# A change to a kernel

A Trainium2 kernel in raw Bass. Each change is traced through the code before it is run; then its result is given, and at the end why.

## The inputs

The reference program's inputs, by name, type and shape:

~~~text
x: float32 [12500, 64]
src: int32 [212500]
dst: int32 [212500]
edge_attr_64: float32 [212500, 64]
L0_gnn_W: float32 [64]
L1_gnn_W1_l: float32 [128, 64]
L1_gnn_b1: float32 [128]
L1_gnn_W1_r: float32 [128, 64]
L1_gnn_W2_l: float32 [64, 128]
L1_gnn_b2: float32 [64]
L1_gnn_W2_r: float32 [64, 128]
L2_gnn_W_fc: float32 [64, 64]
L2_gnn_W_fcr: float32 [64, 64]
L2_gnn_loop_W: float32 [64, 64]
L3_gnn_W: float32 [64, 64]
L3_gnn_b: float32 [64]
~~~

## The kernel

This version passes the check below. Parts that the changes do not touch are left out, as marked.

~~~python
import numpy as np
import concourse.bass as bass
from concourse import mybir
from contextlib import ExitStack
P = 128
N, F, E, HID = 12500, 64, 212500, 128
T = -(-N // P)
CH = 8
GE = CH * P
G = -(-E // GE)
SLOTS = 4
SG = 8
G2 = G // 2
B7 = 7
UT = 2 * B7
TURNS = T // UT
NBAT = T // B7
BL = 12
SB = BL * P
AT = (0, 1, 2, 4, 5)
NS = len(AT)
STEPS = NS * NBAT
HL = STEPS * SB
LEAD = HL - G2 * GE
F1, F3 = F + 1, 3 * F
D3 = 3 * F1
TW = D3 + 1
XR = 4
OHB = 4
BIG = 3.0e38
KC = 2048
LK = 11
NK = 18
KL = KC // P
FIRST = 128
PAD = 16383
BURST = 11
SEG = 4
GPK = KC // GE
GP = G // GPK
FLAT = 16512
RING, OHOT, BIGB = SLOTS * CH * TW * 2, OHB * GE * 2, 17408 * 4
WLAST = (P - 1) * 2
assert G % (2 * SG) == 0 and T % UT == 0 and 0 < LEAD and NS * SB * NBAT >= G2 * GE
assert E <= KC * P and G * GE <= KC * P and N < PAD and KC == 1 << LK and KC * P == 1 << NK
def gnn_kernel(nc, x, first_dst, dst_blk, dst_cols, src_cols, src_keys, dst_keys, ea2, w0, w1, b1, w2, b2, wfcr, wfc,
# ... lines 47 to 49 left out
    ALU = mybir.AluOpType
    ACT = mybir.ActivationFunctionType
    AX = mybir.AxisListType
    ds = bass.ds
    ctx = ExitStack()
    with ctx:
        def sb(name, shape, dt=fp32):
            return ctx.enter_context(nc.sbuf_tensor(name, shape, dt))
        def sem(name):
            return ctx.enter_context(nc.semaphore(name))
        def dram(name, shape, dt=fp32):
            return nc.dram_tensor(name, shape, dt, kind="Internal").ap()
# ... lines 62 to 73 left out
        ohf = ohs[:, 0:CH * P * 4].bitcast(fp32).rearrange("p (k e) -> p k e", k=CH)
        def part(at, n):
            return flat[:, RING + OHOT + at * 4:RING + OHOT + (at + n) * 4].bitcast(fp32)
        xs = sb("xs", [P, T, F])
        hk = sb("hk", [P, T, F])
        dcol = sb("dcol", [P, G * CH])
        idx = sb("idx", [P, G * CH], i32)
        dinv = sb("dinv", [P, T])
        has = sb("has", [P, T])
        nhas = sb("nhas", [P, T])
# ... lines 84 to 109 left out
        agg, cen, sq, hrow, lin = [batch[:, a * B7 * F:b * B7 * F].rearrange("p (t c) -> p t c", t=B7)
                                   for a, b in ((0, 3), (3, 4), (4, 5), (5, 6), (6, 8))]
# ... lines 112 to 126 left out
        scol = part(4 * KC, G * CH)
# ... lines 128 to 138 left out
        pair = ctx.enter_context(nc.psum_tensor("pair", [P, 2 * 512], fp32))
        bank = [pair[:, 0:512], pair[:, 512:1024]]
        fixed = ctx.enter_context(nc.psum_tensor("fixed", [P, 512], fp32))
        wide = ctx.enter_context(nc.psum_tensor("wide", [P, 3 * 512], fp32))
        flip = [ctx.enter_context(nc.psum_tensor(f"flip{i}", [P, 512], fp32))[:, :] for i in range(2)]
# ... lines 144 to 152 left out
        def sems(p, names):
            return {n: sem(f"{n}_{p}") for n in names.split()}
# ... lines 155 to 169 left out
        NIN = 15
        NCONST = 12 + NK - LK
        NB = BL // 2
        ND = 6
        U1 = NS * NB + ND
        U2, U4 = 4, 3
        N0, N1, N2, N3, N4 = 11, 7, 10, 15, 4
        def settle(eng):
            eng.sem_inc(s_settled, 1)
        def load_last(eng, table, t):
            return eng.value_load(lasts[table][0:1, ds(t, 1)], min_val=0, max_val=G - 1)
        def visits(eng, t, a, b, visit):
            visit(a, a + t, True)
            with eng.If(a < b):
                with eng.Fori(a, b) as g:
                    visit(g + 1, g + t + 1, False)
        def seven(tile, m, a=0, b=F):
            return tile[:, ds(m * B7, B7), a:b]
        def each(col, n=F):
            return col.unsqueeze(2).to_broadcast([P, B7, n])
        marks = {}
# ... lines 191 to 200 left out
        def _(pool):
# ... lines 202 to 221 left out
            for p in range(5):
                s = q[p]
                rows_at = landed[p // 3]
                pool.wait_ge(s_tab[p], 16 if p == 0 else 16 * NBAT)
                for g in range(G):
                    slot, st = g % SLOTS, g // SG % 2
# ... lines 228 to 239 left out
        def _(sp):
# ... lines 241 to 253 left out
            def load_stage(n, of):
                sp.dma_start(stage[:, n % 2, :], of[:, n * SG * CH:(n + 1) * SG * CH]).then_inc(staged[n % 2], 16)
            def load_ex(g):
                half, at = (0, g) if g < G2 else (1, G - 1 - g)
                sp.dma_start(exr[:, g % XR, :, 0:2 * F],
                             ex_d[half, LEAD + at * GE:LEAD + (at + 1) * GE, :].rearrange("(k p) c -> p k c", p=P)
                             ).then_inc(exl[g % XR], 16)
            sp.wait_ge(s_in, 16 * NIN)
            load_stage(0, idx)
            load_stage(1, idx)
            NL = G // SG
            for p in range(5):
# ... lines 266 to 275 left out
                for g in range(G):
# ... lines 277 to 281 left out
                    if g % SG == SG - 1:
                        n = g // SG + 2
                        if n < NL:
                            load_stage(n, sidx if p == 4 else idx)
                        elif p < 4:
                            load_stage(n - NL, sidx if p == 3 else idx)
                    if p == 3 and g + XR - 1 < G:
                        if g >= 1:
                            sp.wait_ge(s["ex_free"], g)
# ... lines 291 to 293 left out
        def _(dve):
            steps = [0]
            def link(ins):
                steps[0] += 1
                ins.then_inc(s_prep, 1)
                dve.wait_ge(s_prep, steps[0])
                return steps[0]
            V = nc.vector
            dve.wait_ge(s_const, NCONST)
            dve.wait_ge(s_in, 16 * NIN)
            def over(col):
                return col[:, :].unsqueeze(2).to_broadcast([P, T, F])
            xc = hk[:, :, :]
            link(V.tensor_reduce(has[:, :], xs[:, :, :], AX.X, ALU.add))
            link(V.tensor_scalar(has[:, :], has[:, :], 1.0 / F, None, ALU.mult))
            link(V.tensor_tensor(xc, xs[:, :, :], over(has), ALU.subtract))
            link(V.tensor_tensor(h0, xc, xc, ALU.mult))
            marks["var"] = link(V.tensor_reduce(dinv[:, :], h0, AX.X, ALU.add))
            link(V.tensor_copy(dcol[:, :], dst_i))
            link(V.tensor_copy(g0f[:, :], g0i[:, :]))
            for a in range(GPK):
                marks["below"] = link(V.tensor_scalar(below[:, a, :], thr[0:GP, :], g0f[:, a:a + 1], None, ALU.is_gt))
            dve.wait_ge(s_sq, 1)
            link(V.reciprocal(dinv[:, :], nhas[:, :]))
            link(V.tensor_tensor(xc, xc, over(dinv), ALU.mult))
            link(V.scalar_tensor_tensor(h0, xc, 0.0, w0s[:, :].unsqueeze(1).to_broadcast([P, T, F]), ALU.max, ALU.mult))
            link(V.memset(tb0[:, :, F:F1], 1.0))
            link(V.memset(tb0[:, :, F1 + F:TW:F1], 0.0))
# ... lines 322 to 328 left out
            link(V.memset(lasts[1][0:1, 0:1], 0))
            link(V.tensor_scalar(lasts[0][0:1, 1:T + 1], wide[0:1, 0:T], 1.0, -1.0, ALU.max, ALU.add))
            dve.sem_inc(s_last, 1)
            dve.wait_ge(s_din, 16)
            link(V.tensor_tensor(gate_b[:, :, 0:SB + 1], dst_b[:, :, 1:SB + 2], dst_b[:, :, 0:SB + 1], ALU.is_equal))
            marks["gate"] = link(V.tensor_scalar(gate_b[:, :, 0:SB + 1], gate_b[:, :, 0:SB + 1], -1.0, BIG, ALU.add, ALU.mult))
            dve.wait_ge(s_wz, 1)
            marks["end"] = link(V.tensor_copy(wzu[:, F:2 * F], flip[0][0:F, 0:F]))
            bv = bits.rearrange("p (b j) -> p b j", j=P)
            link(V.tensor_tensor(bv, bv, ident[:, :].unsqueeze(1).to_broadcast([P, NK - LK, P]), ALU.mult))
            link(V.tensor_reduce(sg[:, :], bv, AX.X, ALU.add))
            link(V.tensor_copy(sgm[:, 0:1], sg[:, 0:1]))
            link(V.tensor_copy(sgm[:, NK - LK:NK - LK + 1], sg[:, NK - LK - 1:NK - LK]))
            link(V.tensor_tensor(sgm[:, 1:NK - LK], sg[:, 0:NK - LK - 1], sg[:, 1:NK - LK], ALU.mult))
            dve.wait_ge(s_tab[0], 16)
            link(V.memset(pm[1], 0.0))
            def iotas(s, t, a, n):
                settle(dve)
                V.tensor_scalar(fixed[:, 0:n * P], iota[:, 0:n * P], tpos[:, ds(t, 1)], None, ALU.add).then_inc(s["step"], 1)
            def build(s, a, col):
                base = fixed[:, a % 4 * P:(a % 4 + 1) * P].unsqueeze(1).to_broadcast([P, CH, P])
                def visit(g, v, first):
                    dve.wait_ge(s["oh_free"], v + 1)
                    V.tensor_tensor(ohb[:, ds(v % OHB, 1), :, :].rearrange("p o k e -> p (o k) e"), base,
                                    col[:, ds(g * CH, CH)].unsqueeze(2).to_broadcast([P, CH, P]),
                                    ALU.is_equal).then_inc(s["oh_ready"], 1)
                return visit
            def three(terms):
                return terms.rearrange("p (a c) -> p c a", a=3)
            def column(c, t0):
                return c[:, ds(t0, B7)]
            def chain(s, base, n, ins):
                ins.then_inc(s["step"], 1)
                dve.wait_ge(s["step"], base + n)
            def norm(s, base, n, m, xv, o):
                chain(s, base, n + 1, V.tensor_reduce(mean7[:, :], xv, AX.X, ALU.add))
                settle(dve)
                chain(s, base, n + 2, V.scalar_tensor_tensor(cen[:, :, :], each(mean7[:, :]), -1.0 / F, xv, ALU.mult, ALU.add))
                chain(s, base, n + 3, V.tensor_tensor(sq[:, :, :], cen[:, :, :], cen[:, :, :], ALU.mult))
                settle(dve)
                V.tensor_reduce(var7[:, :], sq[:, :, :], AX.X, ALU.add).then_inc(s["var"], 1)
                dve.wait_ge(s["root"], m + 1)
                settle(dve)
                chain(s, base, n + 4, V.reciprocal(rs7[:, :], sd7[:, :]))
                settle(dve)
                chain(s, base, n + 5, V.scalar_tensor_tensor(o, cen[:, :, :], 0.0, each(rs7[:, :]), ALU.max, ALU.mult))
            def split(s, base, n, hv, to, w):
                settle(dve)
                chain(s, base, n + 1, V.tensor_copy(to[:, :, 0:F], hv))
                chain(s, base, n + 2, V.tensor_tensor(cen[:, :, :], hv, to[:, :, 0:F], ALU.subtract))
                settle(dve)
                chain(s, base, n + 3, V.tensor_copy(to[:, :, w:w + F], cen[:, :, :]))
                chain(s, base, n + 4, V.tensor_tensor(to[:, :, 2 * w:2 * w + F], cen[:, :, :], to[:, :, w:w + F], ALU.subtract))
            def sums_out(s, t, a, width):
                dve.wait_ge(s["sums_ready"], t + 1)
                settle(dve)
                V.tensor_reduce(agg[:, a % B7, 0:width // 3], three(bank[a % 2][:, 0:width]), AX.X, ALU.add).then_inc(
                    s["sums_used"], 1)
            s = q[0]
            with dve.Fori(0, TURNS) as i:
                ga = load_last(dve, 0, i * UT)
                for a in range(UT):
                    t, hb, a7 = i * UT + a, a // B7, a % B7
                    at = i * (2 * N0 + 4) + hb * N0 + a // 4
                    if a % 4 == 0:
                        iotas(s, t, a, min(4, UT - a))
                        dve.wait_ge(s["step"], at + 1)
                    if a7 in AT:
                        n = hb * NS + AT.index(a7)
                        st, h = i * (2 * NS) + n, n % 2
                        dve.wait_ge(f_ld[h], i * (48 * NS) + 48 * (n // 2 + 1))
                        dve.wait_ge(f_st[h], i * (16 * NS) + 16 * (n // 2))
                        dve.wait_ge(f_mm, st + 1)
                        dve.wait_ge(f_scan, st)
                        V.tensor_tensor_scan(pm[h], gate[h], eh, pm[1 - h][:, SB - 1:SB], ALU.add, ALU.max).then_inc(f_scan, 1)
                    gb = load_last(dve, 0, t + 1)
                    visits(dve, t, ga, gb, build(s, a, dcol))
                    sums_out(s, t, a, D3)
                    ga = gb
                    if a7 == B7 - 1:
                        m = i * 2 + hb
                        base = at + 1
                        dve.wait_ge(s["sums_used"], t + 3)
                        settle(dve)
                        chain(s, base, 1, V.tensor_copy(column(has, t - 6), agg[:, :, F:F1].rearrange("p b o -> p (b o)")))
                        chain(s, base, 2, V.tensor_tensor(seven(xs, m), seven(xs, m), agg[:, :, 0:F], ALU.add))
                        settle(dve)
                        norm(s, base, 2, m, seven(xs, m), seven(hk, m))
                        dve.wait_ge(s_tab[1], i * 32 + 16 * hb)
                        split(s, base, 7, seven(hk, m), tr, F)
            link(V.tensor_scalar(dinv[:, :], has[:, :], 1.0, None, ALU.max))
            link(V.reciprocal(dinv[:, :], dinv[:, :]))
            link(V.tensor_scalar(has[:, :], has[:, :], 1.0, None, ALU.min))
            link(V.tensor_scalar(nhas[:, :], has[:, :], -1.0, 1.0, ALU.mult, ALU.add))
            s1 = q[1]
            dve.wait_ge(s_carry, 32)
            with dve.Fori(0, TURNS) as i:
                ga = load_last(dve, 0, i * UT)
                for a in range(UT):
                    t, hb, a7 = i * UT + a, a // B7, a % B7
                    at = i * (2 * N1 + 4) + hb * N1 + a // 4
                    if a % 4 == 0:
                        iotas(s1, t, a, min(4, UT - a))
                        dve.wait_ge(s1["step"], at + 1)
                    if a7 in AT:
                        n = hb * NS + AT.index(a7)
                        st, h = i * (2 * NS) + n, n % 2
                        dve.wait_ge(b_ld[h], i * (64 * NS) + 64 * (n // 2 + 1))
                        dve.wait_ge(b_carry, st)
                        dve.wait_ge(b_xe, st)
                        V.tensor_tensor_scan(mx[:, ::-1], gate[h][:, ::-1], pm[h][:, ::-1],
                                             carry[:, :], ALU.add, ALU.max).then_inc(b_scan, 1)
                        dve.wait_ge(b_scan, st + 1)
                        V.tensor_copy(carry[:, :], mx[:, 0:1]).then_inc(b_carry, 1)
                    gb = load_last(dve, 0, t + 1)
                    visits(dve, t, ga, gb, build(s1, a, dcol))
                    if a7 in AT:
                        dve.wait_ge(b_mm, st + 1)
                        V.tensor_tensor(pm[h], eh, mx, ALU.subtract).then_inc(b_sub, 1)
                    sums_out(s1, t, a, F3)
                    ga = gb
                    if a7 in AT:
                        dve.wait_ge(b_ex, st + 1)
                        dve.wait_ge(s1["flip_full"], i * (2 * U1) + (hb * U1 + AT.index(a7) * NB))
                        V.tensor_tensor(xe, eh, pm[h], ALU.mult).then_inc(b_xe, 1)
                    if a7 == B7 - 1:
                        m = i * 2 + hb
                        base = at + 1
                        done = i * (2 * U1) + (hb + 1) * U1
                        dve.wait_ge(s1["sums_used"], t + 3)
                        chain(s1, base, 1, V.tensor_tensor(cat[:, :, 0:F], agg[:, :, 0:F], each(column(dinv, t - 6)), ALU.mult))
                        settle(dve)
                        V.tensor_copy(cat[:, :, F:2 * F], seven(hk, m)).then_inc(s1["cat"], 1)
                        chain(s1, base, 2, V.tensor_tensor(seven(xs, m), seven(xs, m),
                                                           b2s[:, :].unsqueeze(1).to_broadcast([P, B7, F]), ALU.add))
                        dve.wait_ge(s1["flip_free"], done + 2)
                        chain(s1, base, 3, V.tensor_tensor(seven(xs, m), seven(xs, m), lin[:, :, F:2 * F], ALU.add))
                        dve.wait_ge(s_tab[2], i * 32 + 16 * hb)
                        split(s1, base, 3, lin[:, :, 0:F], tr, F)
            s2 = q[2]
            ksteps = [0]
            loads = [0]
            turned = {j: bursts[j][1][0][0] - LK for j in range(len(bursts)) if bursts[j][0] == "turned"}
            def kstep(ins):
                ksteps[0] += 1
                ins.then_inc(k_step, 1)
            def pairs(n, m, d):
                x, y = keys[n % 2], keys[1 - n % 2]
                if m <= LK and d == m - 1:
                    xv, yv = [a.rearrange("p (u e) -> p u e", e=2 << d) for a in (x, y)]
                    lo, up = slice(0, 1 << d), slice((2 << d) - 1, (1 << d) - 1, -1)
                    ends = [(a[:, :, lo], a[:, :, up]) for a in (xv, yv)]
                else:
                    xv, yv = [a.rearrange("p (u v w) -> p u v w", v=2, w=1 << d) for a in (x, y)]
                    ends = [(a[:, :, 0, :], a[:, :, 1, :]) for a in (xv, yv)]
                (x0, x1), (y0, y1) = ends
                dve.wait_ge(k_step, ksteps[0])
                kstep(V.tensor_tensor(y0, x0, x1, ALU.min))
                kstep(V.tensor_tensor(y1, x0, x1, ALU.max))
            def flip_signs(n, b):
                dve.wait_ge(k_step, ksteps[0])
                kstep(V.tensor_scalar(keys[1 - n % 2], keys[n % 2], sgm[:, b:b + 1], None, ALU.mult))
            def burst(j, n):
                kind, rounds = bursts[j]
                if j == 0:
                    dve.wait_ge(k_in, 32)
                    k16 = keys[1].bitcast(i16)
                    kstep(V.tensor_scalar(k16[:, 1::2], src_k, float(FIRST), None, ALU.add))
                    kstep(V.tensor_copy(k16[:, 0::2], dst_k))
                    flip_signs(1, 0)
                    n = 0
                if kind != "inner":
                    loads[0] += 1
                    dve.wait_ge(k_load, 16 * loads[0])
                    n += 1
                for m, d in rounds:
                    pairs(n, m, d)
                    n += 1
                if j + 1 in turned:
                    flip_signs(n, turned[j + 1])
                    n += 1
                if j in saves:
                    marks["sorted", j] = (ksteps[0], n)
                return n
            def listed(n):
                k16 = keys[n % 2].bitcast(i16)
                dve.wait_ge(k_step, ksteps[0])
                kstep(V.tensor_scalar(src_f, k16[:, 1::2], float(-FIRST), None, ALU.add))
                kstep(V.tensor_copy(dst_f, k16[:, 0::2]))
                dve.wait_ge(k_step, ksteps[0])
                for a in range(GPK):
                    kstep(V.tensor_scalar(below[:, a, :], thr[0:GP, :], src_f[0:GP, a * GE:a * GE + 1], None, ALU.is_gt))
                marks["listed"] = ksteps[0]
            swaps, c2 = 0, 0
            ga = load_last(dve, 0, 0)
            for t in range(T):
                m, a7 = t // B7, t % B7
                if t % 4 == 0:
                    iotas(s2, t, t, min(4, T - t))
                    c2 += 1
                    dve.wait_ge(s2["step"], c2)
                gb = load_last(dve, 0, t + 1)
                visits(dve, t, ga, gb, build(s2, t, dcol))
                sums_out(s2, t, t, F3)
                ga = gb
                if a7 == B7 - 1:
                    dve.wait_ge(s2["sums_used"], t + 3)
                    chain(s2, c2, 1, V.tensor_tensor(sq[:, :, :], agg[:, :, 0:F], each(column(dinv, t - 6)), ALU.mult))
                    chain(s2, c2, 2, V.tensor_tensor(seven(xs, m), seven(xs, m), sq[:, :, :], ALU.add))
                    settle(dve)
                    norm(s2, c2, 2, m, seven(xs, m), hrow[:, :, :])
                    dve.sem_inc(s2["cat"], 1)
                    dve.wait_ge(s2["flip_free"], U2 * (m + 1) + 2)
                    chain(s2, c2, 8, V.tensor_tensor(cen[:, :, :], lin[:, :, F:2 * F], each(column(has, t - 6)), ALU.mult))
                    chain(s2, c2, 9, V.tensor_tensor(sq[:, :, :], lin[:, :, 0:F], each(column(nhas, t - 6)), ALU.mult))
                    chain(s2, c2, 10, V.tensor_tensor(seven(hk, m), cen[:, :, :], sq[:, :, :], ALU.add))
                    c2 += N2
                    marks["tail", m] = c2
                if t % SEG == SEG - 1 and t // SEG < len(bursts):
                    swaps = burst(t // SEG, swaps)
                    if t // SEG == len(bursts) - 1:
                        listed(swaps)
            dve.wait_ge(k_cp, 8)
            V.tensor_copy(sidx, dst_t).then_inc(k_idx, 1)
            dve.wait_ge(s_cnt, 2)
            link(V.tensor_scalar(lasts[1][0:1, 1:T + 1], wide[0:1, 0:T], 1.0, -1.0, ALU.max, ALU.add))
            dve.sem_inc(s_last, 1)
            s3 = q[3]
            def product(g):
                dve.wait_ge(s3["rows_ready"], g + 1)
                V.tensor_tensor(exr[:, ds(g % XR, 1), :, 2 * F:F3].rearrange("p o k c -> p (o k) c"),
                                exr[:, ds(g % XR, 1), :, 0:F].rearrange("p o k c -> p (o k) c"),
                                ring3[:, ds(g % SLOTS, 1), :, :].rearrange("p o k c -> p (o k) c"),
                                ALU.mult).then_inc(s3["slots_free"], 1)
            def build_f(a):
                base = fixed[:, a % 4 * P:(a % 4 + 1) * P].unsqueeze(1).to_broadcast([P, CH // 2, P])
                def visit(g, v, first):
                    if not first:
                        product(g)
                    for half in range(2):
                        k = half * (CH // 2)
                        dve.wait_ge(s3["oh_free"], v * 2 + (half + 1))
                        V.tensor_tensor(ohf[:, k:k + CH // 2, :], base,
                                        dcol[:, ds(g * CH + k, CH // 2)].unsqueeze(2).to_broadcast([P, CH // 2, P]),
                                        ALU.is_equal).then_inc(s3["oh_ready"], 1)
                return visit
            product(0)
            with dve.Fori(0, TURNS) as i:
                ga = load_last(dve, 0, i * UT)
                for a in range(UT):
                    t, hb, a7 = i * UT + a, a // B7, a % B7
                    at = i * (2 * N3 + 4) + hb * N3 + a // 4
                    if a % 4 == 0:
                        iotas(s3, t, a, min(4, UT - a))
                        dve.wait_ge(s3["step"], at + 1)
                    gb = load_last(dve, 0, t + 1)
                    visits(dve, t, ga, gb, build_f(a))
                    dve.wait_ge(s3["sums_ready"], t + 1)
                    settle(dve)
                    V.tensor_copy(agg[:, a7, :], bank[a % 2][:, 0:F3]).then_inc(s3["sums_used"], 1)
                    ga = gb
                    if a7 == B7 - 1:
                        m = i * 2 + hb
                        base = at + 1
                        dve.wait_ge(s3["sums_used"], t + 3)
                        chain(s3, base, 1, V.tensor_scalar(sq[:, :, :], agg[:, :, 0:F], 0.5, None, ALU.max))
                        settle(dve)
                        chain(s3, base, 2, V.reciprocal(hrow[:, :, :], sq[:, :, :]))
                        chain(s3, base, 3, V.tensor_tensor(cen[:, :, :], agg[:, :, F:2 * F], agg[:, :, 2 * F:F3], ALU.add))
                        chain(s3, base, 4, V.tensor_tensor(sq[:, :, :], cen[:, :, :], hrow[:, :, :], ALU.mult))
                        chain(s3, base, 5, V.tensor_tensor(cen[:, :, :], sq[:, :, :], seven(hk, m), ALU.add))
                        settle(dve)
                        chain(s3, base, 6, V.scalar_tensor_tensor(seven(xs, m), cen[:, :, :], 0.0, seven(xs, m), ALU.max, ALU.add))
                        settle(dve)
                        norm(s3, base, 6, m, seven(xs, m), hrow[:, :, :])
                        dve.wait_ge(s_tab[4], i * 32 + 16 * hb)
                        split(s3, base, 11, hrow[:, :, :], tw, F1)
            s4 = q[4]
            dve.wait_ge(s_last, 2)
            with dve.Fori(0, TURNS) as i:
                ga = load_last(dve, 1, i * UT)
                for a in range(UT):
                    t, hb, a7 = i * UT + a, a // B7, a % B7
                    at = i * (2 * N4 + 4) + hb * N4 + a // 4
                    if a % 4 == 0:
                        iotas(s4, t, a, min(4, UT - a))
                        dve.wait_ge(s4["step"], at + 1)
                    gb = load_last(dve, 1, t + 1)
                    visits(dve, t, ga, gb, build(s4, a, scol))
                    sums_out(s4, t, a, D3)
                    ga = gb
                    if a7 == B7 - 1:
                        m = i * 2 + hb
                        base = at + 1
                        dve.wait_ge(s4["sums_used"], t + 3)
                        chain(s4, base, 1, V.tensor_scalar(mean7[:, :], agg[:, :, F:F1].rearrange("p b o -> p (b o)"),
                                                           1.0, None, ALU.max))
                        settle(dve)
                        chain(s4, base, 2, V.reciprocal(rs7[:, :], mean7[:, :]))
                        dve.wait_ge(s4["flip_free"], i * (2 * U4) + (hb + 1) * U4 + 2)
                        chain(s4, base, 3, V.tensor_tensor(cen[:, :, :], lin[:, :, 0:F], each(rs7[:, :]), ALU.mult))
                        chain(s4, base, 4, V.tensor_tensor(seven(xs, m), seven(xs, m), cen[:, :, :], ALU.add))
        @block.scalar
        def _(act):
            S = nc.scalar
            act.dma_start(dst_b, dst_blk).then_inc(s_din, 16)
            act.wait_ge(s_const, NCONST)
            act.wait_ge(s_prep, marks["var"])
            S.activation(nhas[:, :], dinv[:, :], ACT.Sqrt, bias=epsc[:, :], scale=1.0 / F).then_inc(s_sq, 1)
            act.wait_ge(s_prep, marks["tab"])
            act.dma_start(tables[0].rearrange("(t p) c -> p t c", p=P), tb0).then_inc(s_tab[0], 16)
# ... lines 640 to 646 left out
            def load_gate(sm, h, e0):
                act.dma_start(gate[h][0:F, :], gate_d[0, e0:e0 + SB].partition_broadcast(F)).then_inc(sm, 16)
                act.dma_start(gate[h][F:P, :], gate_d[1, e0:e0 + SB].partition_broadcast(F)).then_inc(sm, 16)
            def load_f(st):
                act.dma_start(ea[st % 2], ea2[:, st * SB:(st + 1) * SB]).then_inc(f_ld[st % 2], 16)
                load_gate(f_ld[st % 2], st % 2, st * SB)
            def load_b(st):
                h, b = st % 2, STEPS - 1 - st
                act.dma_start(ea[h], ea2[:, b * SB:(b + 1) * SB]).then_inc(b_ld[h], 16)
                act.dma_start(pm[h], pm_d[b:b + 1, :, :].rearrange("o p e -> (o p) e")).then_inc(b_ld[h], 16)
                load_gate(b_ld[h], h, b * SB + 1)
            def root(s, m):
                act.wait_ge(s["var"], m + 1)
                S.activation(sd7[:, :], var7[:, :], ACT.Sqrt, bias=epsc[:, :], scale=1.0 / F).then_inc(s["root"], 1)
            def rows_of(p, m, width):
                return tables[p][m * B7 * P:(m + 1) * B7 * P, 0:width].rearrange("(t p) c -> p t c", p=P)
            s = q[0]
            load_f(0)
            for m in range(NBAT):
# ... lines 666 to 672 left out
                root(s, m)
                act.wait_ge(s["step"], m // 2 * (2 * N0 + 4) + (m % 2 + 1) * N0 + (2 + m % 2 * 2))
                act.dma_start(rows_of(1, m, F3), tr[:, :, :]).then_inc(s_tab[1], 16)
            act.dma_start(carry[0:F, :], pm[1][F:P, SB - 1:SB]).then_inc(s_carry, 16)
            act.dma_start(carry[F:P, :], pm[1][0:F, SB - 1:SB]).then_inc(s_carry, 16)
# ... lines 678 to 682 left out
            for m in range(NBAT):
# ... lines 684 to 711 left out
                for c, (a, n) in enumerate(((0, 4), (4, 3))):
                    act.wait_ge(s1["flip_full"], u0 + c + 5)
                    S.activation(lin[:, a:a + n, :].rearrange("p b j -> p (b j)"), flip[(u0 + c) % 2][:, 0:n * P],
                                 ACT.Copy).then_inc(s1["flip_free"], 1)
                act.wait_ge(s1["step"], m // 2 * (2 * N1 + 4) + (m % 2 + 1) * N1 + (2 + m % 2 * 2))
                act.dma_start(rows_of(2, m, F3), tr[:, :, :]).then_inc(s_tab[2], 16)
            s2 = q[2]
            for t in range(T):
                m = t // B7
                if t % B7 == B7 - 1:
                    root(s2, m)
                    for c, (a, n) in enumerate(((0, 4), (4, 3))):
                        act.wait_ge(s2["flip_full"], m * U2 + c + 1)
                        S.activation(hT[0:F, a * P:(a + n) * P], flip[c][0:F, 0:n * P],
                                     ACT.Copy).then_inc(s2["flip_free"], 1)
                    act.wait_ge(s_tab[3], 16 * m)
                    for c, (a, n) in enumerate(((0, 4), (4, 3))):
                        act.wait_ge(s2["flip_full"], m * U2 + c + 3)
                        S.activation(lin[:, a:a + n, :].rearrange("p b j -> p (b j)"), flip[c][:, 0:n * P],
                                     ACT.Copy).then_inc(s2["flip_free"], 1)
                    act.wait_ge(s2["flip_free"], U2 * (m + 1) + 2)
                    act.dma_start(rows_of(3, m, F), lin[:, :, 0:F]).then_inc(s_tab[3], 16)
                    act.wait_ge(s2["step"], marks["tail", m])
                j = t // SEG
                if t % SEG == SEG - 1 and j in saves:
# ... lines 737 to 750 left out
            for m in range(NBAT):
                root(s3, m)
                act.wait_ge(s3["step"], m // 2 * (2 * N3 + 4) + (m % 2 + 1) * N3 + (2 + m % 2 * 2))
                act.dma_start(rows_of(4, m, TW), tw[:, :, :]).then_inc(s_tab[4], 16)
            s4 = q[4]
            for m in range(NBAT):
                for c, (a, n) in enumerate(((0, 4), (4, 3))):
                    act.wait_ge(s4["flip_full"], m * U4 + c + 1)
                    S.activation(hT[0:F1, a * P:(a + n) * P], flip[(m * U4 + c) % 2][0:F1, 0:n * P],
                                 ACT.Copy).then_inc(s4["flip_free"], 1)
                act.wait_ge(s4["flip_full"], m * U4 + 3)
                S.activation(lin[:, :, 0:F], flip[(m * U4 + 2) % 2][:, 0:B7 * F].rearrange("p (b c) -> p b c", c=F),
                             ACT.Copy).then_inc(s4["flip_free"], 1)
                act.wait_ge(s4["step"], m // 2 * (2 * N4 + 4) + (m % 2 + 1) * N4 + (2 + m % 2 * 2))
                act.dma_start(out[:, m * B7:(m + 1) * B7, :], xs[:, m * B7:(m + 1) * B7, :]).then_inc(s_out, 16)
        @block.tensor
        def _(pe):
            M = nc.tensor.matmul
            TP = nc.tensor.transpose
# ... lines 770 to 776 left out
            def summing(s, a, width):
                def visit(g, v, first):
                    at_row = [g % SLOTS * (CH * TW * 2) + k * (TW * 2) for k in range(CH)]
                    at_one = [v % OHB * (GE * 2) + (RING + k * P * 2) for k in range(CH)]
                    pe.compute_val(at_row[0] + FLAT)
                    pe.wait_ge(s["rows_ready"], g + 1)
                    pe.compute_val(at_one[0] + (FLAT + WLAST))
                    pe.wait_ge(s["oh_ready"], v + 1)
                    for k in range(1, CH):
                        pe.compute_val(at_row[k] + FLAT)
# ... lines 787 to 794 left out
                return visit
            def credit(s, hots):
                pe.sem_inc(s["oh_free"], hots)
                pe.sem_inc(s["sums_used"], 2)
            def features(h):
                for c in range(3):
                    mm = M(wide[:, c * 512:(c + 1) * 512], wbd[:, :], ea[h][:, c * 512:(c + 1) * 512], start=True, stop=True)
                return mm
            def tile_sums(p, i, a, ga, table, visit):
                t = i * UT + a
                pe.wait_ge(q[p]["sums_used"], t + 1)
                settle(pe)
                gb = load_last(pe, table, t + 1)
                visits(pe, t, ga, gb, visit)
                width = D3 if p in (0, 4) else F3
                M(bank[a % 2][:, 0:width], zb[:, 0:P], zb[:, 0:width], start=False, stop=True).then_inc(q[p]["sums_ready"], 1)
                return gb
# ... lines 812 to 880 left out
            with pe.Fori(0, TURNS) as i:
                ga = load_last(pe, 0, i * UT)
                for a in range(UT):
                    hb = a // B7
                    ga = tile_sums(2, i, a, ga, 0, summing(s2, a, F3))
                    if a % B7 == B7 - 1:
                        pe.wait_ge(s2["cat"], i * 2 + hb + 1)
                        for c, (b, n) in enumerate(((0, 4), (4, 3))):
                            settle(pe)
                            pe.wait_ge(s2["flip_free"], i * (2 * U2) + (hb * U2 + c + 1))
                            settle(pe)
                            for k in range(n):
                                mm = TP(flip[c][0:F, k * P:(k + 1) * P], hrow[:, b + k, :], ident[:, :])
                            mm.then_inc(s2["flip_full"], 1)
                        for c, (b, n) in enumerate(((0, 4), (4, 3))):
                            pe.wait_ge(s2["flip_free"], i * (2 * U2) + (hb * U2 + c + 3))
                            settle(pe)
                            for k in range(n):
                                mm = M(flip[c][:, k * P:(k + 1) * P], hT[0:F, (b + k) * P:(b + k + 1) * P], wzu[:, :],
                                       start=True, stop=True)
                            mm.then_inc(s2["flip_full"], 1)
            pe.wait_ge(k_step, marks["listed"])
            for j in range(8):
# ... lines 904 to 916 left out
            def summing_f(a):
                def visit(g, v, first):
                    pe.wait_ge(s3["slots_free"], g + 1)
                    for k in range(CH):
                        if k % (CH // 2) == 0:
                            pe.wait_ge(s3["oh_ready"], v * 2 + (k // (CH // 2) + 1))
                        mm = M(bank[a % 2][:, 0:F3], ohf[:, k, :], exr[:, ds(g % XR, 1), k, :].rearrange("p o c -> p (o c)"),
                               start=first and k == 0, stop=False)
                        if k == 0 and not first:
                            mm.then_inc(s3["ex_free"], 1)
                        if k % (CH // 2) == CH // 2 - 1:
                            mm.then_inc(s3["oh_free"], 1)
                return visit
            with pe.Fori(0, TURNS) as i:
# ... lines 931 to 937 left out
            with pe.Fori(0, TURNS) as i:
                ga = load_last(pe, 1, i * UT)
                for a in range(UT):
                    hb = a // B7
                    ga = tile_sums(4, i, a, ga, 1, summing(s4, a, D3))
                    if a % B7 == B7 - 1:
                        u0 = hb * U4
                        pe.wait_ge(s4["sums_used"], i * UT + (a + 3))
                        for c, (b, n) in enumerate(((0, 4), (4, 3))):
                            settle(pe)
                            pe.wait_ge(s4["flip_free"], i * (2 * U4) + (u0 + c + 1))
                            settle(pe)
                            for k in range(n):
                                mm = TP(flip[(u0 + c) % 2][0:F1, k * P:(k + 1) * P], agg[:, b + k, 0:F1], ident[:, :])
                            mm.then_inc(s4["flip_full"], 1)
                        pe.wait_ge(s4["flip_free"], i * (2 * U4) + (u0 + 4))
                        settle(pe)
                        for k in range(B7):
                            mm = M(flip[u0 % 2][:, k * F:(k + 1) * F], hT[0:F1, k * P:(k + 1) * P], w3s[:, :],
                                   start=True, stop=True)
                        mm.then_inc(s4["flip_full"], 1)
def kernel(**inputs):
    import concourse.bacc as bacc
# ... lines 961 to 975 left out
    def cols(v):
        v = v.reshape(G, GE)
        v = np.concatenate([v[:G2], v[G2:, ::-1]]).reshape(G * CH, P)
        return v.T
# ... lines 980 to 1007 left out
    for name, v in arrays.items():
        arrays[name] = np.ascontiguousarray(v)
        args[name] = nc.dram_tensor(f"in_{name}", v.shape, mybir.dt.from_np(v.dtype), kind="ExternalInput").ap()
    out = nc.dram_tensor("out", (P, T, F), mybir.dt.float32, kind="ExternalOutput").ap()
# ... lines 1012 to 1015 left out
~~~

## The check

Each version is built for the chip and then run in the instruction-level simulator with its race detector on. The run must end, and the outputs must be finite and agree with the reference within bounds. A version can fail by a data race, a semaphore race, a deadlock, NaN or inf, wrong values, a read of memory that it has not written, or a refusal by the build. The simulator fills memory that was never written with NaN and refuses most reads of bytes that still belong to an earlier tile. The race detector takes semaphore waits and drains, with what follows from them, as order. Queue order serves between TensorE's matmuls and transposes, except in the row-tile case below; on another engine it does not order a compute instruction's write after an earlier compute instruction's read, whatever the distance. It also counts as data races, when nothing orders them, two engines on one PSUM bank and 32-partition quadrant, reads included; two matmuls from different row tiles of one tiling mode into one bank and quadrant; and two Pool instructions in which different Q7 cores both read or both write the same 16 partitions, the cores being counted from each operand's start partition. A wait on an engine's compute instruction covers its earlier compute instructions. Most reads of SBUF or PSUM bytes last written under another tensor's name are refused, padding included.

## Change 1, to the kernel above

~~~diff
--- before.py
+++ after.py
@@ -342,7 +342,9 @@
             link(V.tensor_tensor(sgm[:, 1:NK - LK], sg[:, 0:NK - LK - 1], sg[:, 1:NK - LK], ALU.mult))
             dve.wait_ge(s_tab[0], 16)
             link(V.memset(pm[1], 0.0))
-            def iotas(s, t, a, n):
+            def iotas(s, t, a, n, built=None):
+                if built is not None:
+                    dve.wait_ge(s["oh_ready"], built)
                 settle(dve)
                 V.tensor_scalar(fixed[:, 0:n * P], iota[:, 0:n * P], tpos[:, ds(t, 1)], None, ALU.add).then_inc(s["step"], 1)
             def build(s, a, col):
@@ -384,15 +386,20 @@
                 settle(dve)
                 V.tensor_reduce(agg[:, a % B7, 0:width // 3], three(bank[a % 2][:, 0:width]), AX.X, ALU.add).then_inc(
                     s["sums_used"], 1)
+            def hots(s, chain_steps, i, a, ga, table, visit, per=1):
+                t = i * UT + a
+                if a % 4 == 0:
+                    iotas(s, t, a, min(4, UT - a), None if a == 0 else (ga + t) * per)
+                    dve.wait_ge(s["step"], i * (2 * chain_steps + 4) + (a // B7 * chain_steps + a // 4 + 1))
+                gb = load_last(dve, table, t + 1)
+                visits(dve, t, ga, gb, visit)
+                return gb
             s = q[0]
             with dve.Fori(0, TURNS) as i:
-                ga = load_last(dve, 0, i * UT)
+                ga = hots(s, N0, i, 0, load_last(dve, 0, i * UT), 0, build(s, 0, dcol))
                 for a in range(UT):
                     t, hb, a7 = i * UT + a, a // B7, a % B7
                     at = i * (2 * N0 + 4) + hb * N0 + a // 4
-                    if a % 4 == 0:
-                        iotas(s, t, a, min(4, UT - a))
-                        dve.wait_ge(s["step"], at + 1)
                     if a7 in AT:
                         n = hb * NS + AT.index(a7)
                         st, h = i * (2 * NS) + n, n % 2
@@ -401,10 +408,9 @@
                         dve.wait_ge(f_mm, st + 1)
                         dve.wait_ge(f_scan, st)
                         V.tensor_tensor_scan(pm[h], gate[h], eh, pm[1 - h][:, SB - 1:SB], ALU.add, ALU.max).then_inc(f_scan, 1)
-                    gb = load_last(dve, 0, t + 1)
-                    visits(dve, t, ga, gb, build(s, a, dcol))
+                    if a + 1 < UT:
+                        ga = hots(s, N0, i, a + 1, ga, 0, build(s, a + 1, dcol))
                     sums_out(s, t, a, D3)
-                    ga = gb
                     if a7 == B7 - 1:
                         m = i * 2 + hb
                         base = at + 1
@@ -423,13 +429,10 @@
             s1 = q[1]
             dve.wait_ge(s_carry, 32)
             with dve.Fori(0, TURNS) as i:
-                ga = load_last(dve, 0, i * UT)
+                ga = hots(s1, N1, i, 0, load_last(dve, 0, i * UT), 0, build(s1, 0, dcol))
                 for a in range(UT):
                     t, hb, a7 = i * UT + a, a // B7, a % B7
                     at = i * (2 * N1 + 4) + hb * N1 + a // 4
-                    if a % 4 == 0:
-                        iotas(s1, t, a, min(4, UT - a))
-                        dve.wait_ge(s1["step"], at + 1)
                     if a7 in AT:
                         n = hb * NS + AT.index(a7)
                         st, h = i * (2 * NS) + n, n % 2
@@ -440,17 +443,14 @@
                                              carry[:, :], ALU.add, ALU.max).then_inc(b_scan, 1)
                         dve.wait_ge(b_scan, st + 1)
                         V.tensor_copy(carry[:, :], mx[:, 0:1]).then_inc(b_carry, 1)
-                    gb = load_last(dve, 0, t + 1)
-                    visits(dve, t, ga, gb, build(s1, a, dcol))
-                    if a7 in AT:
                         dve.wait_ge(b_mm, st + 1)
                         V.tensor_tensor(pm[h], eh, mx, ALU.subtract).then_inc(b_sub, 1)
-                    sums_out(s1, t, a, F3)
-                    ga = gb
-                    if a7 in AT:
                         dve.wait_ge(b_ex, st + 1)
                         dve.wait_ge(s1["flip_full"], i * (2 * U1) + (hb * U1 + AT.index(a7) * NB))
                         V.tensor_tensor(xe, eh, pm[h], ALU.mult).then_inc(b_xe, 1)
+                    if a7 < B7 - 1:
+                        ga = hots(s1, N1, i, a + 1, ga, 0, build(s1, a + 1, dcol))
+                    sums_out(s1, t, a, F3)
                     if a7 == B7 - 1:
                         m = i * 2 + hb
                         base = at + 1
@@ -461,6 +461,8 @@
                         V.tensor_copy(cat[:, :, F:2 * F], seven(hk, m)).then_inc(s1["cat"], 1)
                         chain(s1, base, 2, V.tensor_tensor(seven(xs, m), seven(xs, m),
                                                            b2s[:, :].unsqueeze(1).to_broadcast([P, B7, F]), ALU.add))
+                        if a + 1 < UT:
+                            ga = hots(s1, N1, i, a + 1, ga, 0, build(s1, a + 1, dcol))
                         dve.wait_ge(s1["flip_free"], done + 2)
                         chain(s1, base, 3, V.tensor_tensor(seven(xs, m), seven(xs, m), lin[:, :, F:2 * F], ALU.add))
                         dve.wait_ge(s_tab[2], i * 32 + 16 * hb)
@@ -520,17 +522,20 @@
                     kstep(V.tensor_scalar(below[:, a, :], thr[0:GP, :], src_f[0:GP, a * GE:a * GE + 1], None, ALU.is_gt))
                 marks["listed"] = ksteps[0]
             swaps, c2 = 0, 0
-            ga = load_last(dve, 0, 0)
-            for t in range(T):
-                m, a7 = t // B7, t % B7
+            def hots2(t, ga, c2):
                 if t % 4 == 0:
-                    iotas(s2, t, t, min(4, T - t))
+                    iotas(s2, t, t, min(4, T - t), None if t == 0 else ga + t)
                     c2 += 1
                     dve.wait_ge(s2["step"], c2)
                 gb = load_last(dve, 0, t + 1)
                 visits(dve, t, ga, gb, build(s2, t, dcol))
+                return gb, c2
+            ga, c2 = hots2(0, load_last(dve, 0, 0), c2)
+            for t in range(T):
+                m, a7 = t // B7, t % B7
+                if a7 < B7 - 1:
+                    ga, c2 = hots2(t + 1, ga, c2)
                 sums_out(s2, t, t, F3)
-                ga = gb
                 if a7 == B7 - 1:
                     dve.wait_ge(s2["sums_used"], t + 3)
                     chain(s2, c2, 1, V.tensor_tensor(sq[:, :, :], agg[:, :, 0:F], each(column(dinv, t - 6)), ALU.mult))
@@ -538,6 +543,8 @@
                     settle(dve)
                     norm(s2, c2, 2, m, seven(xs, m), hrow[:, :, :])
                     dve.sem_inc(s2["cat"], 1)
+                    if t + 1 < T:
+                        ga, c2 = hots2(t + 1, ga, c2)
                     dve.wait_ge(s2["flip_free"], U2 * (m + 1) + 2)
                     chain(s2, c2, 8, V.tensor_tensor(cen[:, :, :], lin[:, :, F:2 * F], each(column(has, t - 6)), ALU.mult))
                     chain(s2, c2, 9, V.tensor_tensor(sq[:, :, :], lin[:, :, 0:F], each(column(nhas, t - 6)), ALU.mult))
@@ -574,19 +581,15 @@
                 return visit
             product(0)
             with dve.Fori(0, TURNS) as i:
-                ga = load_last(dve, 0, i * UT)
+                ga = hots(s3, N3, i, 0, load_last(dve, 0, i * UT), 0, build_f(0))
                 for a in range(UT):
                     t, hb, a7 = i * UT + a, a // B7, a % B7
                     at = i * (2 * N3 + 4) + hb * N3 + a // 4
-                    if a % 4 == 0:
-                        iotas(s3, t, a, min(4, UT - a))
-                        dve.wait_ge(s3["step"], at + 1)
-                    gb = load_last(dve, 0, t + 1)
-                    visits(dve, t, ga, gb, build_f(a))
+                    if a + 1 < UT:
+                        ga = hots(s3, N3, i, a + 1, ga, 0, build_f(a + 1), 2)
                     dve.wait_ge(s3["sums_ready"], t + 1)
                     settle(dve)
                     V.tensor_copy(agg[:, a7, :], bank[a % 2][:, 0:F3]).then_inc(s3["sums_used"], 1)
-                    ga = gb
                     if a7 == B7 - 1:
                         m = i * 2 + hb
                         base = at + 1
@@ -606,17 +609,15 @@
             s4 = q[4]
             dve.wait_ge(s_last, 2)
             with dve.Fori(0, TURNS) as i:
-                ga = load_last(dve, 1, i * UT)
+                ga = hots(s4, N4, i, 0, load_last(dve, 1, i * UT), 1, build(s4, 0, scol))
                 for a in range(UT):
                     t, hb, a7 = i * UT + a, a // B7, a % B7
                     at = i * (2 * N4 + 4) + hb * N4 + a // 4
-                    if a % 4 == 0:
-                        iotas(s4, t, a, min(4, UT - a))
-                        dve.wait_ge(s4["step"], at + 1)
-                    gb = load_last(dve, 1, t + 1)
-                    visits(dve, t, ga, gb, build(s4, a, scol))
+                    if a7 < B7 - 1:
+                        ga = hots(s4, N4, i, a + 1, ga, 1, build(s4, a + 1, scol))
                     sums_out(s4, t, a, D3)
-                    ga = gb
+                    if a7 == B7 - 1 and a + 1 < UT:
+                        ga = hots(s4, N4, i, a + 1, ga, 1, build(s4, a + 1, scol))
                     if a7 == B7 - 1:
                         m = i * 2 + hb
                         base = at + 1
~~~

### Trace

Step 1. Hunks in the order of the diff.
- `iotas` gains `built`: an optional `dve.wait_ge(s["oh_ready"], built)` before the settle and the write of PSUM tensor `fixed`.
- New `hots`: iota when `a % 4 == 0`, a wait on `s["step"]`, the load of `gb`, and the visits.
- Pass 0: `hots` for tile 0 at the head of a turn, tile a+1 before `sums_out` of tile a.
- Pass 1: the same, with the `b_mm`/`b_sub`/`b_ex`/`b_xe` block moved ahead of the builds and of `sums_out`; at a7 = 6 the builds go between chain 2 and the `flip_free` wait.
- Pass 2: `hots2(t, ga, c2)`, one tile ahead; at a7 = 6 it goes after `dve.sem_inc(s2["cat"], 1)` and before chain 8.
- Pass 3: `hots` with `per=2` and `build_f`.
- Pass 4: `hots` on table 1 and `scol`, at a7 = 6 after `sums_out`.

Step 2. Is `built` the right count? A visit's number is g + t. Tile t starts at v = ga + t, and tile t−1 ended at v = ga + t − 1, so ga + t builds precede tile t. Each increments `oh_ready` once, or twice in pass 3, where `per` is 2. The wait therefore covers every earlier read of `fixed`, from builds already issued by the same engine, and it cannot block for ever. With a = 0 it is None, but the previous turn ended with `sums_ready` waits for tile 13, which PE reaches after `oh_ready` for its last visit. The write-after-read on `fixed` closes.

Step 3. Does the `step` count in `hots` match in pass 0? N0 = 11. Iotas fall at a = 0, 4, 8, 12. In turn 0, a = 0 waits for 1 and a = 4 (issued in trip 3) waits for 2. The batch at a = 6 has base 2 and runs through 3..13: two chains, five in `norm`, four in `split`. The iota for a = 8, issued in trip 7, waits for 11 + 2 + 1 = 14, exactly its own value. a = 12 waits for 15. The batch at a = 13 ends at 26 = 2·11 + 4, and turn 1 starts at 27. The iota never falls on a = 7, the tile built at a batch end, so every wait is exact. Passes 1, 3 and 4 have the same iota positions with N1 = 7, N3 = 15, N4 = 4, so they close as well. The middle insertion in pass 1 at a = 6 builds tile 7, with no iota between its chains 2 and 3.

Step 4. Can building ahead starve PE? Tile a+1 uses bank (a+1) % 2. PE waits `sums_used >= t + 1` with a credit of 2, so tile a+1 needs the sums of tile a−1, which were issued before. PE can thus drain the four-slot `ohb` while DVE builds tile a+1 ahead of the sums of tile a. At a batch end in pass 4, PE waits for `i * UT + (a + 3)`, which needs the sums of tile 6 itself; there `hots` is put after `sums_out`. In pass 2 PE waits for `cat`, and `hots2` follows that increment; the flips then need only PE and ACT. No cycle shows in these.

Step 5. Pass 1's moved block: `pm[h]` is written after `b_mm`, then `b_ex` and a `flip_full` count of the earlier step are awaited, then `xe` is written. `mx` was covered by the `b_scan` wait. The PE and ACT sides of these semaphores are left out, so whether PE issues the features before it needs tile a+1 is not settled here; tile a's builds are all issued by then, and that supports progress.

Step 6. Pass 3: `product(g)` in `build_f` runs ahead by one tile. The first half of `ohf` waits `oh_free >= v * 2 + 1`, credited by PE's matmul of the previous visit, whose builds are issued. PE's next tile needs only sums already issued. Nothing blocks in the printed lines.

Step 7. Pass 2: does an iota ever fall on a tile built at a batch end? There the iota test is on the global t: `if t % 4 == 0` with t up to 97. The tiles after a batch are 7, 14, 21, 28, ...; 28, 56 and 84 are multiples of 4. So at t = 27, `hots2(28, ga, c2)` issues an iota between chain 7 and chain 8.

Step 8. Run that trip by hand. Iotas at 0, 4, ..., 24 make 7, and three finished batches add 3·N2 = 30, so c2 = 37 and `step` is 37. Chains 1 and 2 bring 39; `norm` with n = 2 brings 40 to 44, and its last chain waits for 37 + 7 = 44. Then `hots2` issues the iota, whose completion makes 45. `c2 += 1` gives 38, and `dve.wait_ge(s2["step"], c2)` asks for 38. The semaphore already holds 44, so this wait passes at once and says nothing of the iota.

Step 9. Does anything else order the iota before the build? Next come `load_last`, which reads `lasts` and has no wait on `step`, and then `visits`. The first `visit` waits `s["oh_free"] >= v + 1`, credited by PE for an older slot (four hots ring), which depends on builds before the iota. There is no explicit drain after the iota. Then `V.tensor_tensor(ohb..., base, ...)` reads `fixed[:, 0:P]`, since 28 % 4 = 0, while the iota writes `fixed[:, 0:512]`. The `settle(dve)` inside `iotas` does not cover the write. The Trainium skill's VectorE page says that the drain between DVE operations does not make a same-engine read after write safe without a semaphore.

Step 10. Do later counts fail too? Chain 8 waits 38 + 8 = 46, and the iota plus chain 8 give 46; chains 9 and 10 give 47 and 48; c2 becomes 48, so `marks["tail", 3]` is 48 and is exact. The total is right and only the iota's own wait is too low. No hang follows from it. The same fault returns at t = 55 and t = 83. At t = 97 the guard `t + 1 < T` stops the last trip.

Step 11. Ranking: passes 0 and 1 come first and show no fault in the printed lines, with pass 1's hidden PE order as a small doubt. In pass 2 the one-hots for tile 28 read `fixed` behind an iota that only queue order precedes, on every schedule. The forecast is a data race on `fixed` between two VectorE instructions; the too-low wait may or may not give wrong values as well, but the race is reported whatever the timing.

Verdict before the run: it fails with a data race (chance of passing: 4 in 100).

### Result

The version failed with a data race.

~~~text
RaceCondition: Single-core race (core 0)
READ(fixed) without proper synchronization with prior op WRITE(fixed) which is DVE instruction #1827, but this READ is only synchronized with DVE instructions through #1826.
Prior Instruction I-34399 : DVE TensorScalarPtr out=[dt.float32@fixed_set:[[512, 128], [1, 512]]] in=[dt.float32@iota_set:[[512, 128], [1, 512]], dt.float32@tpos_set+28:[[98, 128], [1, 1]]] op0=AluOpType.add reverse0=False op1=AluOpType.bypass reverse1=False apply_transpose=False is_tensor_scalar_addr=False is_scalar_tensor_tensor=False is_tensor_tensor_scan=False negate_second_output=False  update:S[step_2]++1
Current Instruction I-34413 : DVE TensorTensor out=[dt.bfloat16@flat_set:R[DVE_tmp_34428][[45184, 128], [1, 1024]]] in=[dt.float32@fixed_set:[[512, 128], [0, 8], [1, 128]], dt.float32@dcol_set:R[DVE_tmp_34418][[1664, 128], [1, 8], [0, 128]]] op=AluOpType.is_equal  update:S[oh_ready_2]++1
~~~

## Trying a fix

Steps 7 to 9 already found this fault. The write #1827, I-34399 with `tpos_set+28`, is tile 28's iota; the read I-34413, synchronized only through #1826, is its build. A repair can make `hots2` count the seven chain steps before that iota.

~~~diff
--- before.py
+++ after.py
@@ -523,9 +523,9 @@
                 marks["listed"] = ksteps[0]
             swaps, c2 = 0, 0
-            def hots2(t, ga, c2):
+            def hots2(t, ga, c2, chained=0):
                 if t % 4 == 0:
                     iotas(s2, t, t, min(4, T - t), None if t == 0 else ga + t)
                     c2 += 1
-                    dve.wait_ge(s2["step"], c2)
+                    dve.wait_ge(s2["step"], c2 + chained)
                 gb = load_last(dve, 0, t + 1)
                 visits(dve, t, ga, gb, build(s2, t, dcol))
@@ -545,5 +545,5 @@
                     dve.sem_inc(s2["cat"], 1)
                     if t + 1 < T:
-                        ga, c2 = hots2(t + 1, ga, c2)
+                        ga, c2 = hots2(t + 1, ga, c2, 7)
                     dve.wait_ge(s2["flip_free"], U2 * (m + 1) + 2)
                     chain(s2, c2, 8, V.tensor_tensor(cen[:, :, :], lin[:, :, F:2 * F], each(column(has, t - 6)), ALU.mult))
~~~

For tile 28 the wait becomes 38 + 7 = 45, exactly the iota's own increment, and tiles 56 and 84 follow the same rule. The returned `c2` is unchanged, so chain 8 still waits for 46 and the tail mark stays 48. No wait exceeds what is already issued, so this adds no deadlock. The remaining risk is a fault in the rest of pass 2 or in passes 3 or 4 that the first race hid; the step positions of passes 3 and 4 have no iota inside a batch, which favours a pass. Chance of passing: 87 in 100.

The patched version passed the check.

The pass confirms that waiting for 38 + 7 = 45 orders tile 28's build after its iota, and that the chain's total stays exact; it does not say what a chip would do, where the patched version was not run. This cures the fault with no wait beyond the iota's own increment, and gives up neither the build ahead nor any other part of the change. Advancing `c2` by 7 before the call, and rebasing the last three chains, would be another place. Tiles 56 and 84 were not tested alone.

## Why change 1 failed

The deciding rule, that queue order does not order a VectorE write before a later read, is in the message and in the Trainium skill's VectorE page, which measured stale same-engine reads without a semaphore. Before the change that iota stood at the top of trip 28, after `c2 += N2`, so its wait for 47 + 1 = 48 was exact.

That page measured per-partition scalars and the tail of a tile; here the head of a 512-column PSUM write is read, so harm on a chip is unclear and not run.

The trace in hindsight. The forecast was right. Step 8 decided it by running t = 27 by hand, and step 9 found no other order; both hold. Steps 5, 6 and 9 lean on left-out lines: the PE and ACT side of pass 1, and the calls of `credit` behind `oh_free`. The patched version keeps the pass 1 order, so its run settles step 5's progress doubt in the simulator.

To carry over. When a semaphore-incrementing instruction is moved between links of a chain counted from a running base, recompute the base at the new place: a wait below the value already reached passes at once and does not order the moved instruction before what follows.
